# A change to a kernel

A Trainium2 kernel in raw Bass. Each change is traced through the code before it is run; then its result is given, and at the end why.

## The inputs

From the reference program:

~~~python
kernel_name = 'mk_gnn_resnorm_d1_gnn_r64_a62aba'
_drawn_inputs = setup_inputs
def setup_inputs(seed: int=0):
    np.random.seed(seed)
    _w = jnp.asarray
    def _rec_inputs():
        import jax
        import jax.numpy as jnp
        _gk = jax.random.key(seed)
        x = -0.0003713 + 1 * jax.random.normal(jax.random.fold_in(_gk, 1), (100000, 128), jnp.float32)
        src = jax.random.randint(jax.random.fold_in(_gk, 2), (50000,), 0, 100000, jnp.int32)
        dst = jnp.minimum((100000 * jax.random.uniform(jax.random.fold_in(_gk, 3), (50000,)) ** 2.0).astype(jnp.int32), 99999)
        _o = jnp.argsort(dst, stable=True)
        src = src[_o]
        dst = dst[_o]
        edge_attr_64 = 0.000155561 + 1.00019 * jax.random.normal(jax.random.fold_in(_gk, 11), (50000, 64), jnp.float32)
        return (x, src, dst, edge_attr_64)
    x, src, dst, edge_attr_64 = _rec_inputs()
    def _L0_gnn_setup():
        import jax, jax.numpy as jnp
        import numpy as np
        N, E, D, ED = (100000, 9375, 128, 64)
        RMS_EPS = 1.1920929e-07
        DEG_POWER = 0.5
        key = jax.random.key(seed)
        ks = jax.random.split(key, 12)
        s = 0.05
        return {'x': jax.random.normal(ks[0], (N, D), jnp.float32), 'edge_index': jax.random.randint(ks[1], (2, E), 0, N, jnp.int32), 'edge_attr': jax.random.normal(ks[2], (E, ED), jnp.float32), 'W1n': jax.random.normal(ks[3], (D, D), jnp.float32) * s, 'b1n': jnp.zeros((D,), jnp.float32), 'W2n': jax.random.normal(ks[4], (D, D), jnp.float32) * s, 'b2n': jnp.zeros((D,), jnp.float32), 'W1e': jax.random.normal(ks[5], (ED, D), jnp.float32) * s, 'b1e': jnp.zeros((D,), jnp.float32), 'W2e': jax.random.normal(ks[6], (D, D), jnp.float32) * s, 'b2e': jnp.zeros((D,), jnp.float32), 'gin_eps': jnp.float32(0.0), 'rms_w': jnp.ones((D,), jnp.float32)}
    _L0_gnn_all = _L0_gnn_setup()
    _L0_gnn_in = {k: v for k, v in _L0_gnn_all.items() if k in ('W1n', 'b1n', 'W2n', 'b2n', 'W1e', 'b1e', 'W2e', 'b2e', 'gin_eps', 'rms_w')}
    del _L0_gnn_all
    return {'x': x, 'src': src, 'dst': dst, 'edge_attr_64': edge_attr_64, 'L0_gnn_W1n': _L0_gnn_in['W1n'], 'L0_gnn_b1n': _L0_gnn_in['b1n'], 'L0_gnn_W2n': _L0_gnn_in['W2n'], 'L0_gnn_b2n': _L0_gnn_in['b2n'], 'L0_gnn_W1e': _L0_gnn_in['W1e'], 'L0_gnn_b1e': _L0_gnn_in['b1e'], 'L0_gnn_W2e': _L0_gnn_in['W2e'], 'L0_gnn_b2e': _L0_gnn_in['b2e'], 'L0_gnn_gin_eps': _L0_gnn_in['gin_eps'], 'L0_gnn_rms_w': _L0_gnn_in['rms_w']}
def setup_inputs(seed=0):
    import zlib
    import numpy as np
    out = dict(_drawn_inputs(seed))
    spreads = {'L0_gnn_b1n': (0.0, 0.413),
     'L0_gnn_b2n': (0.0, 0.1),
     'L0_gnn_b1e': (0.0, 2.0),
     'L0_gnn_b2e': (0.0, 2.0),
     'L0_gnn_rms_w': (1.0, 0.2)}
    factors = {'edge_attr_64': 6.833, 'L0_gnn_W1e': 6.826, 'L0_gnn_W2e': 5.415}
    for name, (base, spread) in spreads.items():
        noise = np.random.default_rng([zlib.crc32(name.encode()), seed]).standard_normal(out[name].shape)
        drawn = base * np.exp(spread * noise) if base else spread * noise
        out[name] = jnp.asarray(drawn.astype(out[name].dtype))
    for name, factor in factors.items():
        out[name] = (out[name] * factor).astype(out[name].dtype)
    return out
~~~

## The kernel

This version passes the check below. Parts that the changes do not touch are left out, as marked.

~~~python
import concourse.bass as bass
from concourse import mybir
from contextlib import ExitStack
class Count:
    def __init__(self, i, per, base, first=1, last=2):
        self.i, self.per, self.base, self.first, self.last = i, per, base, first, last
    def __add__(self, k):
        return Count(self.i, self.per, self.base + k, self.first, self.last)
    def __sub__(self, k):
        return Count(self.i, self.per, self.base - k, self.first, self.last)
    def __mul__(self, k):
        return Count(self.i, self.per * k, self.base * k, self.first, self.last)
# ... lines 13 to 21 left out
def build(nc, x, src, dst, edge_attr, W1n, b1n, W2n, b2n, W1e, b1e, W2e, b2e, gin_eps, rms_w, out):
    f32 = mybir.dt.float32
    bf16 = mybir.dt.bfloat16
    f16 = mybir.dt.float16
    i32 = mybir.dt.int32
    ALU = mybir.AluOpType
    ACT = mybir.ActivationFunctionType
    P = 128
    N, D = x.shape
    E, ED = edge_attr.shape
    RMS_EPS = 1.1920929e-07
    EPS_FLOOR = 1e-12
    LN_EPS = 1e-05
    TB = 4
    W = TB * P
    G = 7
    T = -(-E // (P * G * 2 * TB)) * G * 2 * TB
    TG = T // G
    SEG = P * TG
    BATCHES = T // TB
    GB = TG // TB
# ... lines 43 to 54 left out
    assert TG % CHUNK == 0 and T % CHUNK == 0
    DR = 4
    JOIN_STEP = 5
    JOIN_AT = 8
# ... lines 59 to 66 stand in the diff
    HIGHS = -(-N // KEYS)
# ... lines 68 to 74 stand in the diff
    BN = 16
    SPB = BN // TB
    BROWS = BN * P
    BLOCKS = -(-N // BROWS)
    LASTC = (N - (BLOCKS - 1) * BROWS) // P
    assert 0 < LASTC < BN and NREM
# ... lines 81 to 92 left out
    with ExitStack() as ctx:
        def sb(name, shape, dt=f32):
            return ctx.enter_context(nc.sbuf_tensor(name, shape, dt))
        def sem(name):
            return ctx.enter_context(nc.semaphore(name))
        def sems(name, n):
            return [sem(f"{name}{i}") for i in range(n)]
        ident = sb("ident", [P, P])
        iota_i = sb("iota_i", [P, HIGH], i32)
        iota_h = sb("iota_h", [P, HIGH], f16)
        key_i = sb("key_i", [P, KCH], i32)
        key_no = sb("key_no", [P, KCH])
        iota_x = sb("iota_x", [P, COLS], f16)
# ... lines 106 to 108 left out
        w1n = sb("w1n", [D, D])
# ... lines 110 to 113 left out
        eps1 = sb("eps1", [P, 1])
        eps_abs = sb("eps_abs", [P, 1])
        eps_sign = sb("eps_sign", [P, 1])
        eps_inv = sb("eps_inv", [P, 1])
        rms_eps = sb("rms_eps", [P, 1])
        ln_eps = sb("ln_eps", [P, 1])
        bias_r = sb("bias_r", [3, 2, D])
        bias_p = sb("bias_p", [3, 3, 2, D], bf16)
        bias = sb("bias", [P, 2, TB, D], bf16)
        sca_i = sb("sca_i", [P, T], i32)
        fin_i = sb("fin_i", [P, G], i32)
        same = sb("same", [P, G, P])
        joined = sb("joined", [P, G, D])
        thr_i = sb("thr_i", [1, BLOCKS], i32)
        counting = ctx.enter_context(ExitStack())
        def sb(name, shape, dt=f32):
            return counting.enter_context(nc.sbuf_tensor(name, shape, dt))
        hi_i = sb("hi_i", [P, T], i32)
# ... lines 132 to 139 stand in the diff
            return listing.enter_context(nc.sbuf_tensor(name, shape, dt))
        temps = [sb(name, [P, T]) for name in ("gidx", "far", "sca_f", "eqn", "new", "fst", "start", "left", "keep")]
        gidx, far, sca_f, eqn, new, fst, start, left, keep = temps
        listing.close()
        def sb(name, shape, dt=f32):
            return ctx.enter_context(nc.sbuf_tensor(name, shape, dt))
        staged = sb("staged", [P, STAGES, CHUNK, D])
        persistent, early = ctx, ctx.enter_context(ExitStack())
        def sb(name, shape, dt=f32):
            return early.enter_context(nc.sbuf_tensor(name, shape, dt))
        xs = sb("xs", [P, XS, TB, D])
        zeros = sb("zeros", [P, BN, D])
# ... lines 152 to 157 stand in the diff
        high_b = sb("high_b", [BATCHES, W], f16)
        low_m = sb("low_m", [P, P])
        up_m = sb("up_m", [P, P])
        segs = sb("segs", [P, 6, G])
        fin_no_i = sb("fin_no_i", [P, 1], i32)
        fin_no = sb("fin_no", [P, 1])
        flags = sb("flags", [P, 2, G])
        fin_f = sb("fin_f", [P, G])
        block_i = sb("block_i", [1, BLOCKS], i32)
        block_f = sb("block_f", [1, BLOCKS])
        thr_f = sb("thr_f", [1, BLOCKS])
        tops_i = sb("tops_i", [1, G - 1], i32)
        tops_f = sb("tops_f", [1, G - 1])
        src_x = sb("src_x", [P, T], i32)
        src_top = sb("src_top", [P, T])
        cont = sb("cont", [P, T])
        length = sb("length", [P, T])
        deg = sb("deg", [P, DR, TB])
        root = sb("root", [P, 2, TB])
        ds = sb("ds", [P, 2, TB])
# ... lines 178 to 191 stand in the diff
        cand_i = sb("cand_i", [P, CANDS], i32)
        cand_part_i = sb("cand_part_i", [P, 2, CANDS], i32)
        cand_key = sb("cand_key", [P, CANDS])
        cand_new = sb("cand_new", [P, CANDS])
        cand_own = sb("cand_own", [P, CANDS])
        cand_len = sb("cand_len", [P, CANDS])
        cand_len_i = sb("cand_len_i", [P, CANDS], i32)
        cand_low_i = sb("cand_low_i", [P, CANDS], i32)
        summing.close()
        def sb(name, shape, dt=f32):
            return early.enter_context(nc.sbuf_tensor(name, shape, dt))
# ... lines 203 to 209 left out
        def sb(name, shape, dt=f32):
            return persistent.enter_context(nc.sbuf_tensor(name, shape, dt))
# ... lines 212 to 233 left out
        ps = [ctx.enter_context(nc.psum_tensor(f"bank{i}", [P, 512], f32)) for i in range(8)]
# ... lines 235 to 238 left out
        dst_in = sem("dst_in")
        tops_in = sem("tops_in")
        thr_ready = sem("thr_ready")
        ea_padded = sem("ea_padded")
        wts_in = sem("wts_in")
        bias_in = sem("bias_in")
        consts = sem("consts")
# ... lines 246 to 249 left out
        bias_ready = sem("bias_ready")
        iota_set = sem("iota_set")
        dst_set = sem("dst_set")
        dst_cols = sem("dst_cols")
        src_parts = sem("src_parts")
        src_cols = sem("src_cols")
        high_turned = sem("high_turned")
        high_ready = sem("high_ready")
        high_out = sem("high_out")
        high_hot = sem("high_hot")
        steps_ready = sem("steps_ready")
        counted = sem("counted")
        cnt_ready = sem("cnt_ready")
        cnt_turned = sem("cnt_turned")
        digits_ready = sem("digits_ready")
        cand_in = sem("cand_in")
        cand_found = sem("cand_found")
        cand_summed = sem("cand_summed")
        ends_ready = sem("ends_ready")
        ends_turned = sem("ends_turned")
        eps_ready = sem("eps_ready")
        lists_ready = sem("lists_ready")
# ... lines 272 to 329 left out
        def at(n):
            return n.value() if isinstance(n, Count) else n
        def need(eng, s, value):
            if isinstance(value, Count):
                assert value.per * value.first + value.base > 0
            if not (isinstance(value, int) and value <= 0):
                eng.wait_ge(s, at(value))
        def apart(eng, passed):
            eng.sem_inc(passed, 1)
        def run(eng, total, unroll, step, tail=0, peel=0):
            rounds = total // unroll - peel
            for n in range(unroll):
                step(n, n % unroll)
            with eng.Fori(1, rounds) as i:
                for u in range(unroll):
                    step(Count(i, unroll, u, 1, rounds), u)
            for n in range(rounds * unroll, total + tail):
                step(n, n % unroll)
        def run_nodes(eng, step, tail, begin=0):
# ... lines 349 to 386 left out
        ZERO_DMAS = ZERO_TILES + 2
        WEIGHTS = 8
        COUNTS = ((0, 1), (6, 7))
# ... lines 390 to 396 stand in the diff
            return 1 if q * 2 >= GB else 3 if pair_rows(q) else 2
        def ea_loaded(b):
            q = b // 2
            return 16 * sum(ea_dmas(k) for k in range(q % ER, q + 1, ER))
        ag_zero = agg_d[0:NPP * P, :].rearrange("(p i) d -> p i d", p=P)
        def block_rows(t, B):
            lo, w = (N - BROWS * (B + 1), BN) if B < BLOCKS - 1 else (NREM, LASTC)
# ... lines 404 to 410 left out
        def _(sp):
            def src_rows(lo, hi, s, n, landed):
                sp.dma_start(src_x[lo:hi, s * TG:s * TG + n],
                             bass.AP(src.tensor, (G - 1 - s) * SEG + lo * TG, [[TG, hi - lo], [1, n]])).then_inc(landed, 16)
# ... lines 415 to 640 left out
        def _(act):
            def dst_rows(lo, hi, s, first, n):
                act.dma_start(dst_x[lo:hi, s, first:first + n],
                              bass.AP(dst.tensor, (G - 1 - s) * SEG + lo * TG + first - 1, [[TG, hi - lo], [1, n]])
                              ).then_inc(dst_in, 16)
# ... lines 646 to 652 left out
            act.wait_ge(consts, 4)
            act.activation(iota_h[:, :], iota_i[:, :], ACT.Copy).then_inc(iota_set, 1)
            act.wait_ge(src_parts, 1)
            act.activation(src_key[:, :], src_key_i[:, :], ACT.Copy).then_inc(src_cols, 1)
# ... lines 657 to 673 stand in the diff
                act.activation(eaT[:, u % 2, :], ps[2][0:ED, :], ACT.Copy).then_inc(eaT_ready, 1)
            def edge_step(b):
                m, r = b - 3, (b - 3) % 2
                if 0 <= m < BATCHES:
                    act.wait_ge(root_ready, m + 1)
                    need(act, weighed, m - 1)
                    act.activation(ds[:, r, :], root[:, r, :], ACT.Copy, scale=eps_inv[:, 0:1]).then_inc(ds_ready, 1)
                if b < BATCHES:
                    act.wait_ge(h_done, b + 1)
                    need(act, m_done, b - 1)
                    act.activation(he[:, b % 2, :], ps[3][:, :], ACT.Relu, bias=b1e_c[:, 0:1]).then_inc(h_ready, 1)
# ... lines 685 to 713 left out
            def node_step(n, u):
# ... lines 715 to 745 left out
                for m, w in scaled_steps(n, u, 20, 16):
                    v, B, o, h = w % ZR, m // SPB, (w // SPB) % OR, (w % SPB) * TB
                    share = 3 if solo(m) else 1 if not isinstance(B, int) or B < SPLIT else 2 if B < BLOCKS - 2 else 1 if B < BLOCKS - 1 else 2 if m < STEPS - 1 else 0
                    act.wait_ge(offset_ready, at(B + 1))
                    if h == 0:
                        need(act, out_sent[o], B // OR * 16)
                    for j in range(TB - share, TB):
                        last = act.activation(on[:, o, h + j, :], z[:, v, j, :], ACT.Identity,
                                              bias=offset[:, v // SPB, h + j:h + j + 1],
# ... lines 755 to 761 left out
        def _(dve):
            done = [0]
            def link(ins):
                done[0] += 1
                ins.then_inc(dchain, 1)
                dve.wait_ge(dchain, done[0])
            dve.memset(dst_x[:, :, :], NO_NODE).then_inc(dst_padded, 1)
            dve.memset(zeros[:, :, :], 0.0).then_inc(zero_set, 1)
            dve.memset(ea[ROWS:P, :, :, :], 0.0).then_inc(ea_padded, 1)
            dve.memset(rms_eps[:, :], RMS_EPS)
            link(dve.memset(ln_eps[:, :], LN_EPS * RMS_EPS))
# ... lines 773 to 781 stand in the diff
            dve.tensor_scalar(src_key_i[:, :], src_x[:, :], KEYS - 1, None, ALU.bitwise_and)
# ... lines 783 to 815 stand in the diff
                dve.wait_ge(highq_in[0], 16)
                for c in range(KCH):
# ... lines 818 to 929 stand in the diff
                    need(dve, root_ready, b - DR + 1)
                if j == TB // 2:
                    dve.wait_ge(second_counted, b + 1)
                return dve.scalar_tensor_tensor(picked[:, j, :], iota_x[:, :], src_top[:, b * TB + j:b * TB + j + 1],
                                                count_bank(b, j), ALU.is_equal, ALU.mult,
                                                accum_out=deg[:, b % DR, j:j + 1])
            def floor_degrees(b):
                dve.wait_ge(deg_picked, b + 1)
                dve.scalar_tensor_tensor(deg[:, b % DR, :], deg[:, b % DR, :], 1.0, length[:, b * TB:(b + 1) * TB],
                                         ALU.max, ALU.mult).then_inc(deg_floored, 1)
            def invert_degrees(b):
                dve.wait_ge(deg_floored, b + 1)
                dve.reciprocal(deg[:, b % DR, :], deg[:, b % DR, :]).then_inc(deg_ready, 1)
            def sum_tile(b, j):
# ... lines 944 to 951 left out
                dve.scalar_tensor_tensor(sums[:, q, k, :], sums[:, (q - (k == 0)) % SUMP, (k - 1) % (2 * TB), :],
                                         cont[:, t:t + 1], weights[:, b % 2, j, :],
                                         ALU.mult, ALU.add).then_inc(summed, 1)
# ... lines 955 to 1020 left out
            def node_step(n, u):
# ... lines 1022 to 1085 left out
                if live(m, STEPS) and solo(m):
                    B, o, h = m // SPB, (v // SPB) % OR, (v % SPB) * TB
                    if h == 0:
                        dve.wait_ge(rstd_ready, at(B + 1))
                        need(dve, out_sent[o], B // OR * 16)
                    dve.tensor_scalar(on[:, o, h, :], z[:, v, 0, :], neg_mean[:, v // SPB, h:h + 1],
                                      rstd[:, v // SPB, h:h + 1], ALU.add, ALU.mult).then_inc(fin_ready, 1)
# ... lines 1093 to 1106 left out
        def _(pe):
            pe.wait_ge(ident_s, 1)
            pe.wait_ge(src_cols, 1)
            for j in range(TB):
# ... lines 1111 to 1131 stand in the diff
                need(pe, deg_picked if half else first_picked, b - 1)
                for tile in range(half * TB // 2, (half + 1) * TB // 2):
                    for c in range(KCH):
                        last = pe.matmul(count_bank(b, tile), picks[:, s, c, tile * P:(tile + 1) * P], digits[:, c, :],
                                         start=c == 0, stop=c == KCH - 1)
                last.then_inc(second_counted if half else first_counted, 1)
# ... lines 1138 to 1143 left out
            def edge_step(b, u):
                s, r = u % 2, (u - 1) % 2
                if live(b, BATCHES):
                    pe.wait_ge(eaT_ready, at(b + 1))
                    need(pe, h_ready, b)
                    need(pe, joined_ready, (b - 1 - JOIN_STEP) // GB)
                    pe.matmul(ps[3][:, :], w1e[:, :], eaT[:, s, :], start=True, stop=True).then_inc(h_done, 1)
# ... lines 1151 to 1154 left out
                if live(b - 1, BATCHES):
# ... lines 1156 to 1158 left out
                    pe.wait_ge(h_ready, at(b))
# ... lines 1160 to 1165 left out
                if live(b, BATCHES):
                    pick_counts(b, s, 1)
            def join_tails(s, b):
                q, k = ((s + 1) * TG - 1) // (2 * TB) % SUMP, ((s + 1) * TG - 1) % (2 * TB)
                pe.wait_ge(summed, (s + 1) * TG)
# ... lines 1171 to 1184 stand in the diff
            pe.wait_ge(digits_ready, 1)
            turn_inputs(0, 0)
            for b in range(BATCHES + JOIN_STEP + 1):
                edge_step(b, b)
            pe.wait_ge(msg_ready, BATCHES)
            pe.wait_ge(deg_picked, BATCHES)
            pe.wait_ge(joined_ready, G)
            def node_step(n, u):
                m, s = n - 4, (u - 4) % 2
                if live(m, STEPS):
# ... lines 1195 to 1197 left out
                    pe.wait_ge(hn_ready, at(m + 1))
# ... lines 1199 to 1203 left out
                if live(m, STEPS):
                    B, xsl, asl, h = place(m, u - 1)
                    pe.wait_ge(xn_in[xsl], at(block_loads(B, XR)))
# ... lines 1207 to 1242 left out
~~~

## The check

Each version is built for the chip and then run in the instruction-level simulator with its race detector on. The run must end, and the outputs must be finite and agree with the reference within bounds. A version can fail by a data race, a semaphore race, a deadlock, NaN or inf, wrong values, a read of memory that it has not written, or a refusal by the build. The simulator fills memory that was never written with NaN and refuses most reads of bytes that still belong to an earlier tile.

## Change 1, to the kernel above

~~~diff
--- before.py
+++ after.py
@@ -59,8 +59,11 @@
     ROWS = FULL_P // 32 * 32
     SKIP = 1000000.0
     BIG = 65536.0
-    HIGH = -(-N // P)
+    LOW = 2 * P
+    HIGH = -(-N // LOW)
     HIGH += HIGH % 2
+    CS = 4
+    LISTS_AT, TURN_AT, JOINS_AT, OPS = 3, 36, 42, 2
     CHUNK_BITS = 2
     KCH = 1 << CHUNK_BITS
     KEYS = KCH * P
@@ -68,7 +71,7 @@
     DIGIT = 2048
     CANDS = -(-E // DIGIT)
     COLS = HIGHS + CANDS
-    assert COLS <= W // 2 and HIGH <= HIGHS * KCH and DIGIT * CANDS < 65504
+    assert COLS <= W // 2 and 2 * HIGH <= HIGHS * KCH and HIGH <= W and DIGIT * CANDS < 65504
     assert E < 65504 and (N + P) * 2 < 2 ** 24
     NPP = N // P
     NREM = N - NPP * P
@@ -132,8 +135,6 @@
         lo_i = sb("lo_i", [P, T], i32)
         src_key_i = sb("src_key_i", [P, T], i32)
         src_top_i = sb("src_top_i", [P, T], i32)
-        oh_hi = sb("oh_hi", [P, 2, TB, HIGH], f16)
-        steps = sb("steps", [P, 2, TB, P], f16)
         counting.close()
         listing = ctx.enter_context(ExitStack())
         def sb(name, shape, dt=f32):
@@ -152,6 +153,7 @@
         dst_x = sb("dst_x", [P, G, TG + 2], i32)
         dst_hi = sb("dst_hi", [P, T])
         dst_step = sb("dst_step", [P, T])
+        dst_low = sb("dst_low", [P, BATCHES])
         src_key = sb("src_key", [P, T])
         gidx_i = sb("gidx_i", [P, G, TG], i32)
         dst_f = sb("dst_f", [P, G, TG + 2])
@@ -178,14 +180,23 @@
         digits = sb("digits", [P, KCH, COLS], f16)
         ea = sb("ea", [P, ER, 2 * TB, ED])
         highq = sb("highq", [P, ER, 2 * W], f16)
+        stepping = early.enter_context(ExitStack())
+        def sb(name, shape, dt=f32):
+            return stepping.enter_context(nc.sbuf_tensor(name, shape, dt))
+        steps = sb("steps", [P, CS, TB, LOW], f16)
+        stepping.close()
+        def sb(name, shape, dt=f32):
+            return early.enter_context(nc.sbuf_tensor(name, shape, dt))
         picks = sb("picks", [P, 2, KCH, W], f16)
         summing = early.enter_context(ExitStack())
         def sb(name, shape, dt=f32):
             return summing.enter_context(nc.sbuf_tensor(name, shape, dt))
-        cnt = sb("cnt", [P, HIGH])
-        cnt_i = sb("cnt_i", [P, HIGHS * KCH], i32)
-        digit_i = sb("digit_i", [P, HIGHS * KCH], i32)
+        oh_hi = sb("oh_hi", [P, CS, TB, HIGH], f16)
+        cnt = sb("cnt", [P, 2, HIGH])
+        cnt_i = sb("cnt_i", [P, 2, HIGH], i32)
+        digit_i = sb("digit_i", [P, 2, HIGH], i32)
         change = sb("change", [P, P])
+        corner = sb("corner", [P, 2, P])
         ones_f = sb("ones_f", [P, P])
         rows_b = sb("rows_b", [P, 3, G, P])
         masked = sb("masked", [P, G, P])
@@ -390,7 +401,7 @@
         def count_bank(b, j):
             return ps[COUNTS[b % 2][j // 2]][:, j % 2 * (W // 2):j % 2 * (W // 2) + COLS]
         DST_DMAS = G + 2
-        ROW_BANKS = ((2, 3), (0, 1), (6, 7))
+        ROW_BANKS = ((2, 3), (4, 5), (6, 7))
         def pair_rows(q):
             return max(0, min(2 * TB, LAST_T - q * 2 * TB)) if q * 2 < GB else 0
         def ea_dmas(q):
@@ -657,17 +668,17 @@
             act.activation(src_top[:, :], src_top_i[:, :], ACT.Copy).then_inc(src_cols, 1)
             act.wait_ge(high_turned, 1)
             act.activation(high_b[:, :], ps[2][0:BATCHES, :], ACT.Copy).then_inc(high_ready, 1)
+            act.wait_ge(dst_in, DST_DMAS * 16)
+            act.activation(dst_f[:, :, :], dst_x[:, :, :], ACT.Copy).then_inc(dst_set, 1)
             act.wait_ge(dst_cols, 1)
             act.wait_ge(iota_set, 1)
             def count_step(b, u):
-                s = u % 2
-                need(act, counted, b - 1)
-                for j in range(TB):
-                    act.activation(steps[:, s, j, :], iota_h[:, 0:P], ACT.Sign,
+                s = u % CS
+                need(act, counted, b - CS + 1)
+                for j in range(TB - 1):
+                    act.activation(steps[:, s, j, :], iota_h[:, 0:LOW], ACT.Sign,
                                    bias=dst_step[:, bass.ds(at(b * TB + j), 1)]).then_inc(steps_ready, 1)
-            run(act, BATCHES, 2, count_step)
-            act.wait_ge(dst_in, DST_DMAS * 16)
-            act.activation(dst_f[:, :, :], dst_x[:, :, :], ACT.Copy).then_inc(dst_set, 1)
+            run(act, BATCHES, CS, count_step)
             def take_inputs(b, u):
                 act.wait_ge(eaT_done, at(b + 1))
                 need(act, h_done, b - 1)
@@ -773,9 +784,10 @@
             def by_group(tile):
                 return tile[:, :].rearrange("p (g t) -> p g t", t=TG)
             dve.wait_ge(dst_in, DST_DMAS * 16)
-            dve.tensor_scalar(by_group(hi_i), dst_x[:, :, 1:TG + 1], 7, None, ALU.arith_shift_right)
-            link(dve.tensor_scalar(by_group(lo_i), dst_x[:, :, 1:TG + 1], P - 1, None, ALU.bitwise_and))
+            dve.tensor_scalar(by_group(hi_i), dst_x[:, :, 1:TG + 1], 8, None, ALU.arith_shift_right)
+            link(dve.tensor_scalar(by_group(lo_i), dst_x[:, :, 1:TG + 1], LOW - 1, None, ALU.bitwise_and))
             dve.tensor_copy(dst_hi[:, :], hi_i[:, :])
+            dve.tensor_copy(dst_low[:, :], lo_i[:, :].rearrange("p (b j) -> p b j", j=TB)[:, :, TB - 1])
             dve.tensor_scalar(dst_step[:, :], lo_i[:, :], -1.0, 0.5, ALU.mult, ALU.add).then_inc(dst_cols, 1)
             dve.wait_ge(src_first, 48)
             dve.wait_ge(src_rest, 16 * (G - 1))
@@ -783,33 +795,211 @@
             dve.tensor_scalar(src_top_i[:, :], src_x[:, :], 7 + CHUNK_BITS, None, ALU.arith_shift_right).then_inc(src_parts, 1)
             dve.wait_ge(iota_set, 1)
             dve.wait_ge(dst_cols, 1)
-            def count_step(b, u):
-                s = u % 2
-                need(dve, counted, b - 1)
+            dve.wait_ge(src_cols, 2)
+            dve.wait_ge(dst_set, 1)
+            here, before, after = dst_f[:, :, 1:TG + 1], dst_f[:, :, 0:TG], dst_f[:, :, 2:TG + 2]
+            gidx_g, far_g, sca_g, eqn_g, new_g, fst_g, start_g, left_g, keep_g = [by_group(t) for t in temps]
+            def make_lists():
+                dve.tensor_copy(gidx_g, gidx_i[:, :, :])
+                yield
+                dve.memset(keep[:, :], 1.0)
+                yield
+                dve.tensor_tensor(new_g, here, before, ALU.not_equal)
+                yield
+                dve.tensor_tensor(by_group(cont), here, before, ALU.is_equal)
+                yield
+                link(dve.tensor_tensor(eqn_g, here, after, ALU.is_equal))
+                yield
+                dve.memset(keep_g[:, :, 0:1], 0.0)
+                yield
+                dve.memset(by_group(cont)[:, :, 0:1], 0.0)
+                yield
+                dve.tensor_scalar(far[:, :], gidx[:, :], -BIG, None, ALU.add)
+                yield
+                link(dve.tensor_tensor(fst[:, :], gidx[:, :], new[:, :], ALU.mult))
+                yield
+                dve.tensor_tensor_scan(start[:, :], keep[:, :], fst[:, :], 0.0, ALU.mult, ALU.max)
+                yield
+                dve.scalar_tensor_tensor(sca_g, eqn_g, SKIP, here, ALU.mult, ALU.add)
+                yield
+                link(dve.scalar_tensor_tensor(left[:, :], eqn[:, :], -1.0, far[:, :], ALU.add, ALU.mult))
+                yield
+                dve.tensor_copy(sca_i[:, :], sca_f[:, :])
+                yield
+                for k in (1, 2, 4, 8, 16, 32):
+                    link(dve.tensor_tensor(left_g[:, :, 0:TG - k], left_g[:, :, 0:TG - k], left_g[:, :, k:TG], ALU.max))
+                    yield
+                dve.tensor_copy(rows_b[:, 0, :, :], dst_f[:, :, TG:TG + 1].to_broadcast([P, G, P]))
+                yield
+                dve.tensor_copy(rows_b[:, 1, :, :], start_g[:, :, TG - 1:TG].to_broadcast([P, G, P]))
+                yield
+                dve.tensor_copy(rows_b[:, 2, :, :], left_g[:, :, 0:1].to_broadcast([P, G, P])).then_inc(ends_ready, 1)
+                yield
+                dve.tensor_copy(block_f[:, :], block_i[:, :])
+                yield
+                dve.memset(thr_f[:, :], 1.0)
+                yield
+                dve.wait_ge(tops_in, 16)
+                link(dve.tensor_copy(tops_f[:, :], tops_i[:, :]))
+                yield
+                for k in range(G - 1):
+                    link(dve.scalar_tensor_tensor(thr_f[:, :], block_f[:, :], tops_f[:, k:k + 1], thr_f[:, :],
+                                                  ALU.is_le, ALU.add))
+                    yield
+                dve.tensor_scalar(thr_i[:, :], thr_f[:, :], 16.0, None, ALU.mult).then_inc(thr_ready, 1)
+                yield
+                dve.wait_ge(consts, 11)
+                dve.tensor_copy(key_no[:, :], key_i[:, :])
+                yield
+                dve.memset(bias[:, :, :, :], 0.0)
+                yield
+                dve.tensor_copy(fin_no[:, :], fin_no_i[:, :])
+                yield
+                dve.wait_ge(bias_in, 32)
+                for k in range(3):
+                    link(dve.tensor_copy(bias_p[:, k, :, :], bias_r[:, :, :]))
+                    yield
+                    if k < 2:
+                        link(dve.tensor_tensor(bias_r[:, :, :], bias_r[:, :, :], bias_p[:, k, :, :], ALU.subtract))
+                        yield
+                link(dve.tensor_scalar(bias_p[:, 0, :, :], bias_p[:, 0, :, :], ident[0:3, 0:1], None, ALU.mult))
+                yield
+                for k in range(1, 3):
+                    link(dve.scalar_tensor_tensor(bias_p[:, 0, :, :], bias_p[:, k, :, :], ident[0:3, k:k + 1],
+                                                  bias_p[:, 0, :, :], ALU.mult, ALU.add))
+                    yield
+                dve.tensor_copy(bias[0:3, :, :, :], bias_p[:, 0, :, :].unsqueeze(2).to_broadcast([3, 2, TB, D])
+                                ).then_inc(bias_ready, 1)
+                yield
+            def turned(k):
+                for first, n in ((0, TB), (TB, G - TB)):
+                    yield (slice(first, first + n),
+                           ps[ROW_BANKS[k][first // TB]][:, 0:n * P].rearrange("p (g q) -> p g q", q=P))
+            def make_joins():
+                dve.wait_ge(ends_turned, 1)
+                tail = dst_f[:, :, TG:TG + 1]
+                for g, row in turned(0):
+                    dve.tensor_tensor(same[:, g, :], row, tail[:, g, :].to_broadcast([P, row.shape[1], P]), ALU.is_equal)
+                    yield
+                for g, row in turned(1):
+                    dve.tensor_reduce(segs[:, 0, g], row, mybir.AxisListType.X, ALU.max)
+                    yield
+                for g, row in turned(2):
+                    last = dve.tensor_reduce(segs[:, 1, g], row, mybir.AxisListType.X, ALU.max)
+                    yield
+                link(last)
+                for s in range(1, G - 1):
+                    dve.tensor_tensor(segs[:, 0, G - 1 - s:G - s], segs[:, 0, G - 1 - s:G - s], segs[:, 0, G - s:G - s + 1], ALU.max)
+                    yield
+                    link(dve.tensor_tensor(segs[:, 1, s:s + 1], segs[:, 1, s:s + 1], segs[:, 1, s - 1:s], ALU.max))
+                    yield
+                for k, mask in ((1, low_m), (2, up_m)):
+                    for g, row in turned(k):
+                        last = dve.tensor_tensor(masked[:, g, :], row, mask[:, :].unsqueeze(1).to_broadcast([P, row.shape[1], P]),
+                                                 ALU.mult)
+                        yield
+                    link(last)
+                    link(dve.tensor_reduce(segs[:, 1 + k, :], masked[:, :, :], mybir.AxisListType.X, ALU.max))
+                    yield
+                link(dve.tensor_tensor(masked[:, :, :], same[:, :, :], up_m[:, :].unsqueeze(1).to_broadcast([P, G, P]), ALU.mult))
+                yield
+                dve.tensor_reduce(segs[:, 4, :], masked[:, :, :], mybir.AxisListType.X, ALU.max)
+                yield
+                dve.tensor_tensor(segs[:, 2, 0:G - 1], segs[:, 2, 0:G - 1], segs[:, 0, 1:G], ALU.max)
+                yield
+                link(dve.tensor_tensor(segs[:, 3, 1:G], segs[:, 3, 1:G], segs[:, 1, 0:G - 1], ALU.max))
+                yield
+                dve.tensor_tensor(start_g, start_g, segs[:, 2, :].unsqueeze(2).to_broadcast([P, G, TG]), ALU.max)
+                yield
+                link(dve.tensor_tensor(left_g, left_g, segs[:, 3, :].unsqueeze(2).to_broadcast([P, G, TG]), ALU.max))
+                yield
+                link(dve.tensor_tensor(start[:, :], start[:, :], left[:, :], ALU.add))
+                yield
+                link(dve.tensor_scalar(length[:, :], start[:, :], -1.0, BIG + 1.0, ALU.mult, ALU.add))
+                yield
+                for k in range(CANDS):
+                    c = (G - 1 - k * DIGIT // SEG) * TG + k * DIGIT % TG
+                    last = dve.scalar_tensor_tensor(cand_own[:, k:k + 1], gidx[:, c:c + 1], k * DIGIT + 1.0, length[:, c:c + 1],
+                                                    ALU.is_equal, ALU.mult)
+                    yield
+                dve.memset(ones_f[:, :], 1.0).then_inc(cand_found, 1)
+                yield
+                tail = dst_f[:, :, TG]
+                dve.tensor_scalar(flags[:, 0, :], segs[:, 4, :], 0.0, None, ALU.is_equal)
+                yield
+                dve.tensor_scalar(flags[:, 1, :], tail, float(N), None, ALU.is_lt)
+                yield
+                link(dve.tensor_scalar(fin_f[:, :], tail, fin_no[:, 0:1], None, ALU.subtract))
+                yield
+                link(dve.tensor_tensor(flags[:, 0, :], flags[:, 0, :], flags[:, 1, :], ALU.mult))
+                yield
+                link(dve.tensor_tensor(fin_f[:, :], fin_f[:, :], flags[:, 0, :], ALU.mult))
+                yield
+                link(dve.tensor_scalar(fin_f[:, :], fin_f[:, :], fin_no[:, 0:1], None, ALU.add))
+                yield
+                dve.tensor_copy(fin_i[:, :], fin_f[:, :]).then_inc(lists_ready, 1)
+                yield
+                dve.wait_ge(cand_in, 16)
+                dve.tensor_scalar(cand_part_i[:, 0, :], cand_i[:, :], KEYS - 1, None, ALU.bitwise_and)
+                yield
+                dve.tensor_scalar(cand_part_i[:, 1, :], cand_i[:, :], 7 + CHUNK_BITS, None, ALU.arith_shift_right)
+                yield
+                dve.tensor_copy(iota_x[:, 0:HIGHS], iota_h[:, 0:HIGHS])
+                yield
+                dve.memset(cand_new[:, 0:1], 1.0)
+                yield
+                link(dve.tensor_tensor(cand_new[:, 1:CANDS], cand_i[:, 1:CANDS], cand_i[:, 0:CANDS - 1], ALU.not_equal))
+                yield
+                dve.tensor_copy(cand_key[:, :], cand_part_i[:, 0, :])
+                yield
+                dve.tensor_copy(iota_x[:, HIGHS:COLS], cand_part_i[:, 1, :])
+                yield
+                dve.wait_ge(wts_in, 16 * WEIGHTS)
+                link(dve.tensor_scalar(eps1[:, :], eps1[:, :], 1.0, None, ALU.add))
+                yield
+                dve.tensor_scalar(eps_sign[:, :], eps1[:, :], 0.0, 2.0, ALU.is_ge, ALU.mult)
+                yield
+                link(dve.scalar_tensor_tensor(eps_abs[:, :], eps1[:, :], -1.0, eps1[:, :], ALU.mult, ALU.max))
+                yield
+                link(dve.tensor_scalar(eps_abs[:, :], eps_abs[:, :], EPS_FLOOR, None, ALU.max))
+                yield
+                link(dve.scalar_tensor_tensor(eps1[:, :], eps_sign[:, :], -1.0, eps_abs[:, :], ALU.add, ALU.mult))
+                yield
+                dve.tensor_scalar(w1n[:, :], w1n[:, :], eps1[:, 0:1], None, ALU.mult)
+                yield
+                dve.reciprocal(eps_inv[:, :], eps1[:, :]).then_inc(eps_ready, 1)
+                yield
+            lists, joins = make_lists(), make_joins()
+            def count_step(b):
+                s = b % CS
+                need(dve, counted, b - CS + 1)
                 for j in range(TB):
-                    dve.tensor_scalar(oh_hi[:, s, j, :], iota_h[:, :], dst_hi[:, bass.ds(at(b * TB + j), 1)], None,
-                                      ALU.is_equal).then_inc(high_hot, 1)
-            run(dve, BATCHES, 2, count_step)
-            dve.wait_ge(consts, 11)
-            dve.tensor_copy(key_no[:, :], key_i[:, :])
-            dve.memset(bias[:, :, :, :], 0.0)
-            dve.tensor_copy(fin_no[:, :], fin_no_i[:, :])
-            dve.wait_ge(bias_in, 32)
-            for k in range(3):
-                link(dve.tensor_copy(bias_p[:, k, :, :], bias_r[:, :, :]))
-                if k < 2:
-                    link(dve.tensor_tensor(bias_r[:, :, :], bias_r[:, :, :], bias_p[:, k, :, :], ALU.subtract))
-            link(dve.tensor_scalar(bias_p[:, 0, :, :], bias_p[:, 0, :, :], ident[0:3, 0:1], None, ALU.mult))
-            for k in range(1, 3):
-                link(dve.scalar_tensor_tensor(bias_p[:, 0, :, :], bias_p[:, k, :, :], ident[0:3, k:k + 1],
-                                              bias_p[:, 0, :, :], ALU.mult, ALU.add))
-            dve.tensor_copy(bias[0:3, :, :, :], bias_p[:, 0, :, :].unsqueeze(2).to_broadcast([3, 2, TB, D])
-                            ).then_inc(bias_ready, 1)
+                    t = b * TB + j
+                    if j < TB - 1:
+                        dve.tensor_scalar(oh_hi[:, s, j, :], iota_h[:, :], dst_hi[:, t:t + 1], None,
+                                          ALU.is_equal).then_inc(high_hot, 1)
+                    else:
+                        dve.tensor_scalar(steps[:, s, j, :], iota_h[:, 0:LOW], dst_low[:, b:b + 1], 0.5,
+                                          ALU.is_ge, ALU.subtract)
+                        dve.tensor_scalar(oh_hi[:, s, j, :], iota_h[:, :], dst_hi[:, t:t + 1], 2.0,
+                                          ALU.is_equal, ALU.mult).then_inc(high_hot, 1)
+                    if j % (TB // OPS) == 0 and LISTS_AT <= b:
+                        next(lists if b < JOINS_AT else joins, None)
+            for b in range(BATCHES):
+                if b == TURN_AT:
+                    for _ in lists:
+                        pass
+                count_step(b)
+            for _ in joins:
+                pass
+            dve.tensor_tensor(change[:, 1:P], ident[:, 1:P], ident[:, 0:P - 1], ALU.subtract)
+            dve.tensor_copy(change[:, 0:1], ident[:, 0:1])
+            dve.memset(corner[:, :, :], 0.0)
+            link(dve.tensor_copy(corner[:, 0, 0:1], ident[:, P - 1:P]))
+            dve.tensor_scalar(corner[:, 1, 0:1], ident[:, P - 1:P], -1.0, None, ALU.mult)
             dve.wait_ge(counted, BATCHES)
-            dve.tensor_copy(cnt[:, 0:512], ps[0][:, :])
-            dve.tensor_copy(cnt[:, 512:HIGH], ps[1][:, 0:HIGH - 512])
-            dve.tensor_tensor(change[:, 1:P], ident[:, 1:P], ident[:, 0:P - 1], ALU.subtract)
-            dve.tensor_tensor(change[:, 0:1], ident[:, 0:1], ident[:, P - 1:P], ALU.add).then_inc(cnt_ready, 1)
+            dve.tensor_copy(cnt[:, 0, :], ps[0][:, 0:HIGH])
+            dve.tensor_copy(cnt[:, 1, :], ps[1][:, 0:HIGH]).then_inc(cnt_ready, 1)
             def pick_column(b, c):
                 return dve.tensor_scalar(picks[:, b % 2, c, :], highq[:, b // 2 % ER, b % 2 * W:(b % 2 + 1) * W], key_no[:, c:c + 1], None, ALU.is_equal)
             def pick_columns(b):
@@ -818,112 +1008,24 @@
                     last = pick_column(b, c)
                 last.then_inc(picks_ready, 1)
             pick_columns(0)
-            dve.wait_ge(dst_set, 1)
-            here, before, after = dst_f[:, :, 1:TG + 1], dst_f[:, :, 0:TG], dst_f[:, :, 2:TG + 2]
-            gidx_g, far_g, sca_g, eqn_g, new_g, fst_g, start_g, left_g, keep_g = [by_group(t) for t in temps]
-            dve.tensor_copy(gidx_g, gidx_i[:, :, :])
-            dve.memset(keep[:, :], 1.0)
-            dve.tensor_tensor(new_g, here, before, ALU.not_equal)
-            dve.tensor_tensor(by_group(cont), here, before, ALU.is_equal)
-            link(dve.tensor_tensor(eqn_g, here, after, ALU.is_equal))
-            dve.memset(keep_g[:, :, 0:1], 0.0)
-            dve.memset(by_group(cont)[:, :, 0:1], 0.0)
-            dve.tensor_scalar(far[:, :], gidx[:, :], -BIG, None, ALU.add)
-            link(dve.tensor_tensor(fst[:, :], gidx[:, :], new[:, :], ALU.mult))
-            dve.tensor_tensor_scan(start[:, :], keep[:, :], fst[:, :], 0.0, ALU.mult, ALU.max)
-            dve.scalar_tensor_tensor(sca_g, eqn_g, SKIP, here, ALU.mult, ALU.add)
-            link(dve.scalar_tensor_tensor(left[:, :], eqn[:, :], -1.0, far[:, :], ALU.add, ALU.mult))
-            dve.tensor_copy(sca_i[:, :], sca_f[:, :])
-            for k in (1, 2, 4, 8, 16, 32):
-                link(dve.tensor_tensor(left_g[:, :, 0:TG - k], left_g[:, :, 0:TG - k], left_g[:, :, k:TG], ALU.max))
-            dve.tensor_copy(rows_b[:, 0, :, :], dst_f[:, :, TG:TG + 1].to_broadcast([P, G, P]))
-            dve.tensor_copy(rows_b[:, 1, :, :], start_g[:, :, TG - 1:TG].to_broadcast([P, G, P]))
-            dve.tensor_copy(rows_b[:, 2, :, :], left_g[:, :, 0:1].to_broadcast([P, G, P])).then_inc(ends_ready, 1)
-            dve.tensor_copy(block_f[:, :], block_i[:, :])
-            dve.memset(thr_f[:, :], 1.0)
-            dve.wait_ge(tops_in, 16)
-            link(dve.tensor_copy(tops_f[:, :], tops_i[:, :]))
-            for k in range(G - 1):
-                link(dve.scalar_tensor_tensor(thr_f[:, :], block_f[:, :], tops_f[:, k:k + 1], thr_f[:, :],
-                                              ALU.is_le, ALU.add))
-            dve.tensor_scalar(thr_i[:, :], thr_f[:, :], 16.0, None, ALU.mult).then_inc(thr_ready, 1)
-            dve.memset(cnt_i[:, HIGH:HIGHS * KCH], 0)
-            dve.wait_ge(cnt_turned, 1)
-            dve.tensor_scalar(cnt_i[:, 0:512], ps[4][:, :], 0.5, 0.25, ALU.mult, ALU.add)
-            link(dve.tensor_scalar(cnt_i[:, 512:HIGH], ps[5][:, 0:HIGH - 512], 0.5, 0.25, ALU.mult, ALU.add))
-            link(dve.tensor_scalar(digit_i[:, :], cnt_i[:, :], DIGIT - 1, None, ALU.bitwise_and))
-            dve.tensor_copy(digits[:, :, 0:HIGHS], digit_i[:, :].rearrange("p (h c) -> p c h", c=KCH))
-            dve.wait_ge(cand_in, 16)
-            dve.tensor_scalar(cand_part_i[:, 0, :], cand_i[:, :], KEYS - 1, None, ALU.bitwise_and)
-            dve.tensor_scalar(cand_part_i[:, 1, :], cand_i[:, :], 7 + CHUNK_BITS, None, ALU.arith_shift_right)
-            dve.tensor_copy(iota_x[:, 0:HIGHS], iota_h[:, 0:HIGHS])
-            dve.memset(cand_new[:, 0:1], 1.0)
-            link(dve.tensor_tensor(cand_new[:, 1:CANDS], cand_i[:, 1:CANDS], cand_i[:, 0:CANDS - 1], ALU.not_equal))
-            dve.tensor_copy(cand_key[:, :], cand_part_i[:, 0, :])
-            dve.tensor_copy(iota_x[:, HIGHS:COLS], cand_part_i[:, 1, :])
-            dve.wait_ge(ends_turned, 1)
-            def turned(k):
-                for first, n in ((0, TB), (TB, G - TB)):
-                    yield (slice(first, first + n),
-                           ps[ROW_BANKS[k][first // TB]][:, 0:n * P].rearrange("p (g q) -> p g q", q=P))
-            tail = dst_f[:, :, TG:TG + 1]
-            for g, row in turned(0):
-                dve.tensor_tensor(same[:, g, :], row, tail[:, g, :].to_broadcast([P, row.shape[1], P]), ALU.is_equal)
-            for g, row in turned(1):
-                dve.tensor_reduce(segs[:, 0, g], row, mybir.AxisListType.X, ALU.max)
-            for g, row in turned(2):
-                last = dve.tensor_reduce(segs[:, 1, g], row, mybir.AxisListType.X, ALU.max)
-            link(last)
-            for s in range(1, G - 1):
-                dve.tensor_tensor(segs[:, 0, G - 1 - s:G - s], segs[:, 0, G - 1 - s:G - s], segs[:, 0, G - s:G - s + 1], ALU.max)
-                link(dve.tensor_tensor(segs[:, 1, s:s + 1], segs[:, 1, s:s + 1], segs[:, 1, s - 1:s], ALU.max))
-            for k, mask in ((1, low_m), (2, up_m)):
-                for g, row in turned(k):
-                    last = dve.tensor_tensor(masked[:, g, :], row, mask[:, :].unsqueeze(1).to_broadcast([P, row.shape[1], P]),
-                                             ALU.mult)
-                link(last)
-                link(dve.tensor_reduce(segs[:, 1 + k, :], masked[:, :, :], mybir.AxisListType.X, ALU.max))
-            link(dve.tensor_tensor(masked[:, :, :], same[:, :, :], up_m[:, :].unsqueeze(1).to_broadcast([P, G, P]), ALU.mult))
-            dve.tensor_reduce(segs[:, 4, :], masked[:, :, :], mybir.AxisListType.X, ALU.max)
-            dve.tensor_tensor(segs[:, 2, 0:G - 1], segs[:, 2, 0:G - 1], segs[:, 0, 1:G], ALU.max)
-            link(dve.tensor_tensor(segs[:, 3, 1:G], segs[:, 3, 1:G], segs[:, 1, 0:G - 1], ALU.max))
-            dve.tensor_tensor(start_g, start_g, segs[:, 2, :].unsqueeze(2).to_broadcast([P, G, TG]), ALU.max)
-            link(dve.tensor_tensor(left_g, left_g, segs[:, 3, :].unsqueeze(2).to_broadcast([P, G, TG]), ALU.max))
-            link(dve.tensor_tensor(start[:, :], start[:, :], left[:, :], ALU.add))
-            link(dve.tensor_scalar(length[:, :], start[:, :], -1.0, BIG + 1.0, ALU.mult, ALU.add))
-            for k in range(CANDS):
-                c = (G - 1 - k * DIGIT // SEG) * TG + k * DIGIT % TG
-                last = dve.scalar_tensor_tensor(cand_own[:, k:k + 1], gidx[:, c:c + 1], k * DIGIT + 1.0, length[:, c:c + 1],
-                                                ALU.is_equal, ALU.mult)
-            dve.memset(ones_f[:, :], 1.0).then_inc(cand_found, 1)
-            tail = dst_f[:, :, TG]
-            dve.tensor_scalar(flags[:, 0, :], segs[:, 4, :], 0.0, None, ALU.is_equal)
-            dve.tensor_scalar(flags[:, 1, :], tail, float(N), None, ALU.is_lt)
-            link(dve.tensor_scalar(fin_f[:, :], tail, fin_no[:, 0:1], None, ALU.subtract))
-            link(dve.tensor_tensor(flags[:, 0, :], flags[:, 0, :], flags[:, 1, :], ALU.mult))
-            link(dve.tensor_tensor(fin_f[:, :], fin_f[:, :], flags[:, 0, :], ALU.mult))
-            link(dve.tensor_scalar(fin_f[:, :], fin_f[:, :], fin_no[:, 0:1], None, ALU.add))
-            dve.tensor_copy(fin_i[:, :], fin_f[:, :]).then_inc(lists_ready, 1)
             dve.wait_ge(cand_summed, 1)
-            dve.tensor_scalar(cand_len_i[:, :], ps[4][:, 0:CANDS], 0.25, None, ALU.add)
-            link(dve.tensor_tensor(cand_new[:, :], cand_new[:, :], ps[4][:, 0:CANDS], ALU.mult))
+            dve.tensor_scalar(cand_len_i[:, :], ps[2][:, 0:CANDS], 0.25, None, ALU.add)
+            link(dve.tensor_tensor(cand_new[:, :], cand_new[:, :], ps[2][:, 0:CANDS], ALU.mult))
             link(dve.tensor_scalar(cand_low_i[:, :], cand_len_i[:, :], 65536 - DIGIT, None, ALU.bitwise_and))
             link(dve.tensor_copy(cand_len[:, :], cand_low_i[:, :]))
             link(dve.scalar_tensor_tensor(cand_len[:, :], cand_new[:, :], 0.0, cand_len[:, :], ALU.is_gt, ALU.mult))
+            dve.wait_ge(cnt_turned, 1)
+            dve.tensor_scalar(cnt_i[:, 0, :], ps[4][:, 0:HIGH], 0.5, 0.25, ALU.mult, ALU.add)
+            link(dve.tensor_scalar(cnt_i[:, 1, :], ps[5][:, 0:HIGH], 0.5, 0.25, ALU.mult, ALU.add))
+            link(dve.tensor_scalar(digit_i[:, :, :], cnt_i[:, :, :], DIGIT - 1, None, ALU.bitwise_and))
+            for half in range(2):
+                dve.tensor_copy(digits[:, :, 0:HIGHS].rearrange("p (a f) h -> p f a h", f=2)[:, half, :, :],
+                                digit_i[:, half, :].rearrange("p (h a) -> p a h", a=2))
             for c in range(KCH):
                 last = dve.scalar_tensor_tensor(digits[:, c, HIGHS:COLS], cand_key[:, :], key_no[:, c:c + 1], cand_len[:, :],
                                                 ALU.is_equal, ALU.mult)
             last.then_inc(digits_ready, 1)
-            dve.wait_ge(wts_in, 16 * WEIGHTS)
-            link(dve.tensor_scalar(eps1[:, :], eps1[:, :], 1.0, None, ALU.add))
-            dve.tensor_scalar(eps_sign[:, :], eps1[:, :], 0.0, 2.0, ALU.is_ge, ALU.mult)
-            link(dve.scalar_tensor_tensor(eps_abs[:, :], eps1[:, :], -1.0, eps1[:, :], ALU.mult, ALU.max))
-            link(dve.tensor_scalar(eps_abs[:, :], eps_abs[:, :], EPS_FLOOR, None, ALU.max))
-            link(dve.scalar_tensor_tensor(eps1[:, :], eps_sign[:, :], -1.0, eps_abs[:, :], ALU.add, ALU.mult))
-            dve.tensor_scalar(w1n[:, :], w1n[:, :], eps1[:, 0:1], None, ALU.mult)
-            dve.reciprocal(eps_inv[:, :], eps1[:, :]).then_inc(eps_ready, 1)
             dve.memset(sums[:, SUMP - 1, 2 * TB - 1, :], 0.0)
-            dve.wait_ge(src_cols, 2)
             def degree(b, j):
                 if j == 0:
                     dve.wait_ge(first_counted, b + 1)
@@ -1111,21 +1213,35 @@
                 last = pe.transpose(ps[2][0:BATCHES, j * P:(j + 1) * P],
                                     src_key[:, :].rearrange("p (b j) -> p j b", j=TB)[:, j, :], ident[:, :])
             last.then_inc(high_turned, 1)
-            def count_step(b, u):
-                s = u % 2
+            def count_step(b):
+                s = b % CS
                 for j in range(TB):
-                    pe.wait_ge(high_hot, at(b * TB + j + 1))
-                    pe.wait_ge(steps_ready, at(b * TB + j + 1))
-                    first = isinstance(b, int) and b == 0 and j == 0
-                    end = isinstance(b, int) and b == BATCHES - 1 and j == TB - 1
-                    pe.matmul(ps[0][:, :], steps[:, s, j, :], oh_hi[:, s, j, 0:512], start=first, stop=end)
-                    last = pe.matmul(ps[1][:, 0:HIGH - 512], steps[:, s, j, :], oh_hi[:, s, j, 512:HIGH],
-                                     start=first, stop=end)
+                    pe.wait_ge(high_hot, b * TB + j + 1)
+                    pe.wait_ge(steps_ready, b * (TB - 1) + min(j + 1, TB - 1))
+                    first, end = b == 0 and j == 0, b == BATCHES - 1 and j == TB - 1
+                    for half in range(2):
+                        last = pe.matmul(ps[half][:, 0:HIGH], steps[:, s, j, half * P:(half + 1) * P], oh_hi[:, s, j, :],
+                                         start=first, stop=end)
                 last.then_inc(counted, 1)
-            run(pe, BATCHES, 2, count_step, peel=1)
+            def turn_rows():
+                pe.wait_ge(high_ready, 1)
+                pe.wait_ge(ends_ready, 1)
+                for k in range(3):
+                    for s in range(G):
+                        last = pe.transpose(ps[ROW_BANKS[k][s // TB]][:, s % TB * P:(s % TB + 1) * P], rows_b[:, k, s, :],
+                                            ident[:, :])
+                last.then_inc(ends_turned, 1)
+            for b in range(BATCHES):
+                if b == TURN_AT:
+                    turn_rows()
+                count_step(b)
+            pe.wait_ge(cand_found, 1)
+            pe.matmul(ps[2][:, 0:CANDS], ones_f[:, :], cand_own[:, :], start=True, stop=True).then_inc(cand_summed, 1)
             pe.wait_ge(cnt_ready, 1)
-            pe.matmul(ps[4][:, :], change[:, :], cnt[:, 0:512], start=True, stop=True)
-            pe.matmul(ps[5][:, 0:HIGH - 512], change[:, :], cnt[:, 512:HIGH], start=True, stop=True).then_inc(cnt_turned, 1)
+            pe.matmul(ps[4][:, 0:HIGH], change[:, :], cnt[:, 0, :], start=True, stop=False)
+            pe.matmul(ps[4][:, 0:HIGH], corner[:, 0, :], cnt[:, 1, :], start=False, stop=True)
+            pe.matmul(ps[5][:, 0:HIGH], change[:, :], cnt[:, 1, :], start=True, stop=False)
+            pe.matmul(ps[5][:, 0:HIGH], corner[:, 1, :], cnt[:, 0, :], start=False, stop=True).then_inc(cnt_turned, 1)
             pe.wait_ge(wts_in, 16 * WEIGHTS)
             def pick_counts(b, s, half):
                 pe.wait_ge(picks_ready, b + 1)
@@ -1171,14 +1287,6 @@
                 pe.wait_ge(h_ready, min(b + 1, BATCHES))
                 pe.matmul(ps[3][:, 0:D], same[:, s, :], sums[:, q, k, :], start=True, stop=True
                           ).then_inc(tails_summed, 1)
-            pe.wait_ge(ends_ready, 1)
-            for k in range(3):
-                for s in range(G):
-                    last = pe.transpose(ps[ROW_BANKS[k][s // TB]][:, s % TB * P:(s % TB + 1) * P], rows_b[:, k, s, :],
-                                        ident[:, :])
-            last.then_inc(ends_turned, 1)
-            pe.wait_ge(cand_found, 1)
-            pe.matmul(ps[4][:, 0:CANDS], ones_f[:, :], cand_own[:, :], start=True, stop=True).then_inc(cand_summed, 1)
             pe.wait_ge(consts, 11)
             pe.wait_ge(bias_ready, 1)
             pe.wait_ge(lists_ready, 1)
~~~

### Trace

1. The hunks in order.
- Constants: `LOW` = 256, `HIGH` = 392 (was 782), `CS` = 4, `LISTS_AT, TURN_AT, JOINS_AT, OPS` = 3, 36, 42, 2. The assert is changed.
- SBUF: `oh_hi` and `steps` leave `counting`. `dst_low` is added. `steps` shares bytes with `picks`. `oh_hi`, two-half `cnt`, `cnt_i`, `digit_i`, and `corner` go in `summing`.
- `ROW_BANKS` middle pair becomes banks 4, 5.
- ACT: `dst_f` is made earlier; there are three `steps` tiles per batch, over four slots.
- DVE: 8-bit split, `dst_low`, lists and joins as generators inside the count loop, new `change`/`corner`, new digit layout; candidate sum read from bank 2.
- PE: unrolled count over two halves, `turn_rows` at batch 36, candidate sum moved to bank 2, four difference matmuls.

2. Sizes. With E = 50000: T = 392, TG = 56, BATCHES = 98, HIGHS = ceil(100000/512) = 196, CANDS = 25, COLS = 221. The assert has 2*392 = 784 <= 196*4 = 784, and 392 <= 512. `iota_h[:, 0:LOW]` needs 256 of 392 columns. Each count matmul has 392 fp32 columns, 1568 bytes, inside one 2 KiB bank. Everything fits.

3. Are the counts right? For tiles j = 0..2 ACT gives Sign(l - lo + 0.5), which is ±1, times a one-hot of 1. For j = 3 DVE gives (l >= lo) - 0.5, which is ±0.5, times a one-hot of 2. Both products are ±1. `dst_low` takes column `TB - 1` of each batch of `lo_i`, matching t = 4b + 3. So cnt[l, h] = 2*#(lo <= l) - total.

4. Do the differences close at row boundaries? `change[:, m]` is e_m - e_(m-1), and column 0 is e_0. Half 0 row 0 is cnt0[0] + cnt1[127] = 2*c0 - total + total = 2*c0. Half 1 row 0 is cnt1[0] - cnt0[127] = 2*c128. `corner` supplies exactly +e_127 and -e_127 in column 0. The factor 0.5 plus 0.25 then yields the count.

5. Digit layout: node = hi*256 + half*128 + p, so node >> 9 = hi // 2 and the chunk is 2*(hi % 2) + half. `"p (a f) h -> p f a h"` with f = half and `"p (h a) -> p a h"` give c = 2a + f. All 196 columns of all four chunks are written, so dropping the `cnt_i` padding memset leaves no hole.

6. ACT and PE counting semaphores. `run(act, 98, 4, ...)`: steps 0..3 are peeled, i = 1..23 in the loop, then 96 and 97. At i = 1, u = 0 the wait on `counted` is 4 - 3 = 1, satisfying the positive assert. ACT increments `steps_ready` three times a batch; PE waits 3b + 1, 2, 3, 3. At b = 97 that is 292, 293, 294, 294, and the total is 294. For j = 3 PE relies on `high_hot` 4b + 4, carried by the `oh_hi` instruction after the DVE `steps` instruction. The Trainium skill calls the VectorE queue strict FIFO.

7. Slot reuse: batch 4 overwrites slot 0 after `counted` >= 1; batch 97 writes slot 1 after 94, so batch 93 is finished. Both writers wait `b - CS + 1`. Closed.

8. Does `picks` clobber `steps`? `steps` is 4*4*256*2 = 8192 bytes and `picks` is 2*4*512*2 = 8192. `pick_columns(0)` follows `dve.wait_ge(counted, BATCHES)`, after PE's last read. That closes it. `oh_hi` takes 12544 bytes in `summing`; the tensors allocated over it are left out, but the shown `sums` memset comes after the counted wait.

9. Do the temps clobber `hi_i`, `lo_i`, `src_key_i` or `src_top_i`? DVE now waits `dst_cols` 1 and `src_cols` 2 before the lists, so its own and ACT's readers are done. `dst_f` is covered by `dst_set`. PE no longer reads from that region.

10. Can the interleave deadlock? By b = 36 DVE has run all of `lists`, which increments `ends_ready`; only then does PE need it in `turn_rows`. PE has counted batches 0..35 by then. DVE's first join at b = 42 waits `ends_turned`. DVE can issue 36..39 after `counted` 33..36, and at 40 it waits `counted` 37, which PE reaches after `turn_rows` and batch 36. No cycle. `tops_in`, `cand_in` and `wts_in` now stand before `cnt_ready`, as `bias_in` already did; their issuing lines are left out.

11. PSUM banks. Counting holds 0 and 1; the transposes use 2..7. ACT's read of bank 2 is ordered by `pe.wait_ge(high_ready, 1)`. The candidate matmul into bank 2 waits `cand_found`, later in DVE order than all `turned` reads. Banks 4 and 5 are rewritten after `cnt_ready`, later still. `turn_inputs(0, 0)` follows `digits_ready`, after DVE read bank 2. Banks 0 and 1 are re-used after `cnt` is copied out. Closed.

12. Constants read earlier. `gidx_i` and `block_i` were read after `consts` 11. Now `dve.tensor_copy(gidx_g, gidx_i[:, :, :])` and `dve.tensor_copy(block_f[:, :], block_i[:, :])` precede it. What remains is transitive: `iota_set` follows ACT's `consts` 4, and `dst_set` follows `high_turned`, which follows PE's `ident_s`. Whether their writers are covered depends on left-out producer lines. Unresolved risk. `low_m`, `up_m`, `fin_no_i` and `key_i` are still read after 11.

13. DVE chains. In the generators the links stand where they stood; an interposed count instruction only separates the pairs further. In the new tail, `dve.memset(corner[:, :, :], 0.0)` is followed by `link(dve.tensor_copy(corner[:, 0, 0:1], ...))` with no wait between. Is this overlapping write pair a race? The Trainium skill measures stale reads after a write, and says the next operation does not start until the pipe empties; for write after write it names no hazard. The pair is a small risk. PE's reads wait `cnt_ready`, on a later DVE instruction.

14. Space: `counting` shrinks by 12512 + 2048 bytes and `summing` grows by about 13.6 KB, while later tenants of `summing`'s region are left out. The total cannot be formed.

15. Weighing: arithmetic, semaphore counts, slots and banks all close. The riskiest new access is the early `gidx_i` read, with `block_i` beside it; `iota_set` and `dst_set` could close it only through unseen producers. The `corner` pair comes next. No printed line shows a failure, so a pass is forecast, with a data race as the main alternative.

Verdict before the run: it passes the check (chance of passing: 66 in 100).

### Result

The version failed with a data race.

~~~text
RaceCondition: Single-core race (core 0)
READ(gidx_i) without proper synchronization with prior op WRITE(gidx_i) which is Pool instruction #13, but this READ is only synchronized with Pool instructions through #11.
Prior Instruction I-1380 :  PL Iota out=[dt.int32@gidx_i_set:[[392, 128], [1, 392]]] pattern=[[-7168, 7], [1, 56]] base=43009 channel_multiplier=56  update:S[consts]++1
Current Instruction I-8925 : DVE TensorCopy out=[dt.float32@gidx_set:[[392, 128], [1, 392]]] in=[dt.int32@gidx_i_set:[[392, 128], [1, 392]]] 
~~~

## Trying a fix

Step 12 found it: `gidx_i`, written by Pool #13, is read with DVE ordered only through Pool #11. `consts` 11 must precede `make_lists`' first copy, covering `block_i` too. Step 13's overlapping `corner` writes need a link after the memset, as the kernel separates such writes elsewhere.

~~~diff
--- before.py
+++ after.py
@@ -801,4 +801,5 @@
             gidx_g, far_g, sca_g, eqn_g, new_g, fst_g, start_g, left_g, keep_g = [by_group(t) for t in temps]
             def make_lists():
+                dve.wait_ge(consts, 11)
                 dve.tensor_copy(gidx_g, gidx_i[:, :, :])
                 yield
@@ -849,5 +850,4 @@
                 dve.tensor_scalar(thr_i[:, :], thr_f[:, :], 16.0, None, ALU.mult).then_inc(thr_ready, 1)
                 yield
-                dve.wait_ge(consts, 11)
                 dve.tensor_copy(key_no[:, :], key_i[:, :])
                 yield
@@ -995,5 +995,5 @@
             dve.tensor_tensor(change[:, 1:P], ident[:, 1:P], ident[:, 0:P - 1], ALU.subtract)
             dve.tensor_copy(change[:, 0:1], ident[:, 0:1])
-            dve.memset(corner[:, :, :], 0.0)
+            link(dve.memset(corner[:, :, :], 0.0))
             link(dve.tensor_copy(corner[:, 0, 0:1], ident[:, P - 1:P]))
             dve.tensor_scalar(corner[:, 1, 0:1], ident[:, P - 1:P], -1.0, None, ALU.mult)
~~~

The earlier kernel read both iotas after `consts` 11, so moving that wait to the first list step restores the order. The wait already had to pass before batch 36; a deadlock would need Pool to wait on list work before its eleventh increment, which is unlikely. The link adds one `dchain` count through its own helper. No space changes. Left-out tenants over `oh_hi` and `steps` may still hide a second race. Chance of passing: 77 in 100.

The patched version passed the check.

The pass confirms the order restored for `gidx_i`; the patched version was not run on a chip. This cures the fault and keeps the change. DVE's queue now waits for all eleven counts at the first list step, inside batch 3. A deadlock could also have come from Pool waiting on counting past that point, and not only on list work. Pool's lines are left out, so only the run, which ended, shows that neither happens. Calling `block_i` one of "both iotas" is a guess, since its writer is left out. No run tested the `corner` link alone, so "need a link" is not proven.

## Why change 1 failed

A read on one engine must be ordered behind the write on another, and a wait covers only the increments it counts and what is ordered before them. The checker's message states this for the list's first read. Before the change, `dve.wait_ge(consts, 11)` stood after the count loop and ahead of that copy on the same queue.

The Trainium skill's architecture page says engines are independent and that unsynchronised access to one memory is a real hazard. A chip could therefore read stale indices (not run).

The trace in hindsight. Step 12 saw the weaker waits and then left the matter as "Unresolved risk". Step 15 turned that into "No printed line shows a failure". The evidence was printed: the diff puts DVE's wait for the full count behind the reads, and ACT's count of 4 proves only four of eleven increments. None of the other waits is shown to ask for the rest.

Step 13 took only part of what the page says for `corner`. It used the skill's statement about the pipe emptying, but the same page says that gap is not a data-visibility fence and that a next op that is not held starts earlier. The page measures only reads after writes, so it does not settle a write pair. The patched version links the memset before both column writes. No run shows whether the checker would have reported the pair.

The arithmetic, semaphore counts and byte figures recount correctly.

To carry over. When work is moved earlier on an engine's queue, list every wait it used to follow. For each one that orders something the work reads or writes, check that it, or another wait that gives the same order, still comes before the first such access. A wait for a lower count of the same semaphore does not by itself cover a producer whose increment comes later.
